# A change to a kernel

A Trainium2 kernel in raw Bass. Each change is traced through the code before it is run; then its result is given, and at the end why.

## The inputs

From the reference program:

~~~python
kernel_name = 'mk_flamingo_gated_d2_seqx_r4_9b6004'
~~~

The reference program's inputs, by name, type and shape:

~~~text
x: float32 [8, 256, 512]
ctx_2048: float32 [8, 256, 512]
g_xattn: float32 [2]
g_ffn: float32 [2]
L0_xattn_q_w: float32 [512, 512]
L0_xattn_q_b: float32 [512]
L0_xattn_k_w: float32 [512, 512]
L0_xattn_k_b: float32 [512]
L0_xattn_v_w: float32 [512, 512]
L0_xattn_v_b: float32 [512]
L0_xattn_k_img_w: float32 [512, 512]
L0_xattn_k_img_b: float32 [512]
L0_xattn_v_img_w: float32 [512, 512]
L0_xattn_v_img_b: float32 [512]
L0_xattn_o_w: float32 [512, 512]
L0_xattn_o_b: float32 [512]
L0_xattn_norm_q_w: float32 [512]
L0_xattn_norm_k_w: float32 [512]
L0_xattn_norm_k_img_w: float32 [512]
L0_ffn_w_gate: float32 [2048, 512]
L0_ffn_w_up: float32 [2048, 512]
L0_ffn_w_down: float32 [512, 2048]
L0_ffn_ln_weight: float32 [2048]
L1_xattn_Wq: float32 [512, 2048]
L1_xattn_Wk: float32 [512, 2048]
L1_xattn_Wv: float32 [512, 2048]
L1_xattn_Wo: float32 [2048, 512]
L1_ffn_ln1_w: float32 [512]
L1_ffn_ln2_w: float32 [512]
L1_ffn_kv_d_w: float32 [512, 128]
L1_ffn_q_d_w: float32 [512, 128]
L1_ffn_k_u_w: float32 [128, 256]
L1_ffn_v_u_w: float32 [128, 512]
L1_ffn_q_u_w: float32 [128, 256]
L1_ffn_rope_k_w: float32 [512, 256]
L1_ffn_rope_q_w: float32 [128, 256]
L1_ffn_o_w: float32 [512, 512]
L1_ffn_sh_gate: float32 [512, 256]
L1_ffn_sh_up: float32 [512, 256]
L1_ffn_sh_down: float32 [256, 512]
L1_ffn_r_gate: float32 [7, 512, 256]
L1_ffn_r_up: float32 [7, 512, 256]
L1_ffn_r_down: float32 [7, 256, 512]
L1_ffn_router_w: float32 [512, 7]
L1_ffn_router_b: float32 [7]
~~~

## The kernel

This version passes the check below. Parts that the changes do not touch are left out, as marked.

~~~python
from contextlib import ExitStack
import numpy as np
import concourse.bass as bass
from concourse import mybir
F32 = mybir.dt.float32
F32R = mybir.dt.float32r
BF16 = mybir.dt.bfloat16
ALU = mybir.AluOpType
AF = mybir.ActivationFunctionType
AX = mybir.AxisListType
WORDS = 53208
# ... lines 12 to 18 stand in the diff
        self.sem, self.val, self.at, self.lag = sem, val, at, lag
def flat(marks):
# ... lines 21 to 25 left out
class Queue:
    def __init__(self, sem, lag=0.0):
        self.sem, self.n, self.seen, self.todo, self.clock, self.lag, self.table = sem, 0, {}, [], 0.0, lag, None
    def wait(self, *after):
        last = {}
        for m in flat(after):
            if id(m.sem) not in last or last[id(m.sem)].val < m.val:
                last[id(m.sem)] = m
        for m in last.values():
            if self.seen.get(id(m.sem), 0) < m.val:
# ... lines 36 to 40 left out
        self.table = op.table or self.table
# ... lines 42 to 57 left out
class Op:
    def __init__(self, queue, length, emits, after, slot=None, flight=None, quiet=False, table=None):
        self.quiet, self.table = quiet, table
        self.queue, self.length, self.emits, self.slot, self.flight = queue, length, emits, slot, flight
        self.after = list(flat(after))
        self.ready = max([m.at + m.lag for m in self.after], default=0.0)
    def start(self):
        load = 1300.0 if self.table and self.table != self.queue.table else 0.0
        return max(self.queue.clock, self.ready) + load
    def now(self):
        return self.queue.put(self)
class Slot:
    def __init__(self, sem):
        self.sem, self.n = sem, 0
class Plan:
    def __init__(self):
        self.later, self.jobs = [], []
    def add(self, due, job, held=True, early=0.0):
# ... lines 76 to 114 left out
    def __init__(self, core, start, end):
        self.core, self.free, self.waiting, self.asked = core, [(start, end, [])], [], 0
    def find(self, words, low, high):
        best = None
        for i, (start, end, marks) in enumerate(self.free):
# ... lines 120 to 132 left out
    def take(self, words, due, low=0, high=WORDS):
# ... lines 134 to 145 left out
        _, begin, marks = found[0]
        rest = []
# ... lines 148 to 152 left out
        self.free = rest
        return begin, marks
    def give(self, begin, words, marks):
        self.free = sorted([*self.free, (begin, begin + words, list(flat(marks)))], key=lambda f: f[0])
class Ring:
    def __init__(self, items=(), marks=(), uses=None, memory=None):
        self.free, self.turn, self.left, self.memory, self.places = [(i, list(marks)) for i in items], 0, uses, memory, {}
    def add(self, item, places, marks):
        self.places[id(item)] = places
        self.back(item, marks)
    def take(self, turn=None, readers=1):
# ... lines 164 to 167 left out
        self.free = [f for f in self.free if f is not best]
# ... lines 169 to 185 left out
    def __init__(self, ring, item, free, readers):
        self.ring, self.item, self.free, self.readers, self.ends = ring, item, free, readers, []
    def done(self, *marks):
        self.ends += marks
        self.readers -= 1
        assert self.readers >= 0
        if not self.readers:
            self.ring.back(self.item, self.ends)
class Core:
    def __init__(self, nc, stack):
# ... lines 196 to 201 left out
        self.bank = [stack.enter_context(nc.psum_tensor(f"bank{i}", [128, 512], F32)) for i in range(8)]
        self.base = (nc.sbuf_base + 31) // 32 * 32
        stack.enter_context(nc.sbuf_tensor("memory", [128, WORDS], F32))
# ... lines 205 to 217 left out
    def new(self, shape, dt=F32):
        at = self.top
        self.top += self.words(shape, dt)
        assert self.top <= FIXED, self.top
        return self.tile(shape, dt, at)
    def ring(self, plan, due, uses, count, *specs, slots=0, step=0.0, within=(0, WORDS)):
        ring = Ring(uses=uses, memory=self.memory)
        for i in range(count):
            plan.add(due + i * step, self.grow(ring, due + i * step, specs, slots, within), held=False)
        return ring
    def grow(self, ring, due, specs, slots, within):
        item, places, free = [], [], []
# ... lines 230 to 239 left out
    def fixed(self, count, *specs):
        items = [tuple(self.new(*s) for s in specs) for _ in range(count)]
        return Ring([i[0] if len(i) == 1 else i for i in items])
    def sem(self, name):
        return self.stack.enter_context(self.nc.semaphore(name))
    def slots(self, n):
        self.names += n
        return [Slot(self.sem(f"dma{self.names - i}")) for i in range(n)]
    def engines_done(self):
        return [q.last() for q in (self.pe, self.act, self.dve, self.pool)]
    def arrival(self, start, n):
        self.bus = max(self.bus, start) + n / 360.0
        return self.bus + 910.0
    def load(self, slot, out, in_, *after):
        n = 4 * out.free_size() * out.partition_size()
        return Op(self.sp, 475.0, [lambda e: e.dma_start(out, in_)], after, slot, lambda now: self.arrival(now + 650.0, n))
    store = load
    def copy(self, out, in_, *after, scale=1.0, func=AF.Copy, bias=None, accum=None):
        more = {k: v for k, v in (("bias", bias), ("accum_out", accum)) if v is not None}
        return Op(self.act, 45.0 + 0.86 * out.free_size() + (95.0 if accum is not None else 0.0) + (100.0 if bias is not None else 0.0)
                  + (0.0 if isinstance(scale, float) else 85.0),
                  [lambda e: e.activation(out, in_, func, scale=scale, **more)], after, table=func if func in TABLES else None)
    def move(self, pairs, *after):
        act = [lambda e, o=o, i=i: e.activation(o, i, AF.Copy) for o, i in pairs]
        dve = [lambda e, o=o, i=i: e.tensor_copy(o, i) for o, i in pairs]
        return (Op(self.act, sum(45.0 + 0.86 * o.free_size() for o, _ in pairs), act, after),
                Op(self.dve, sum(70.0 + 1.05 * o.free_size() for o, _ in pairs), dve, after))
    def both(self, out, a, b, op, *after):
        return Op(self.dve, 70.0 + 1.05 * out.free_size(), [lambda e: e.tensor_tensor(out, a, b, op)], after)
    def join(self, out, a, b, op, *after):
        return self.both(out, a, b, op, *after), self.pool_both(out, a, b, op, *after)
    def scalars(self, out, a, s0, s1, op0, op1, *after, fast=False):
        more = () if op1 is None else (op1,)
        return Op(self.dve, 70.0 + (0.55 if fast else 1.1) * out.free_size() + 52.0 * sum(not isinstance(s, (float, type(None))) for s in (s0, s1)),
                  [lambda e: e.tensor_scalar(out, a, s0, s1, op0, *more)], after)
    def fused(self, out, a, s, b, op0, op1, *after):
        return Op(self.dve, 90.0 + 1.1 * out.free_size(),
                  [lambda e: e.scalar_tensor_tensor(out, a, s, b, op0, op1)], after)
    def reduce(self, out, in_, op, *after, **more):
        return Op(self.dve, 70.0 + 1.05 * in_.free_size(), [lambda e: e.tensor_reduce(out, in_, AX.X, op, **more)], after)
# ... lines 280 to 286 left out
    def op(self, queue, length, emit, *after):
        return Op(queue, length, [emit], after)
    def turns(self, pairs, ident, *after):
        emits = [lambda e, o=o, i=i: e.transpose(o, i, ident) for o, i in pairs]
        cols = sum(i.free_size() for _, i in pairs)
        return Op(self.pe, 0.86 * cols if ident.dtype == F32 else 5.0 * len(pairs) + 0.42 * sum(o.free_size() for o, _ in pairs), emits, after)
    def products(self, parts, *after):
        emits = [lambda e, p=p: e.matmul(p[0], p[1], p[2], start=p[3], stop=p[4]) for p in parts]
        return Op(self.pe, sum(0.5 * p[2].free_size() if p[1].dtype == F32 else 2.5 + 0.417 * max(p[2].free_size(), 192) for p in parts), emits, after)
def f32(ap):
    return ap.bitcast(F32)
def mm3(core, out, pairs, his, los, free, first=True, last=True, piece=4):
    hh = [[out, lh, rh, False, False] for lh, ll, rh, rl in pairs]
    rest = [[out, l, r, False, False] for lh, ll, rh, rl in pairs for l, r in ((lh, rl), (ll, rh))]
# ... lines 301 to 307 left out
def split(core, hi, lo, src, *after, near=False):
# ... lines 309 to 312 left out
    rest = core.join if near else core.both
    l = yield rest(lo, src, f32(hi), ALU.subtract, h, *after)
    return h, l
def split_in(core, hi, lo, src, load, piece, free):
    m = yield load
    his, los = [], []
    for i in range(0, hi.free_size(), piece):
        c = slice(i, min(i + piece, hi.free_size()))
        h, l = yield from split(core, hi[:, c], lo[:, c], src[:, c], m, free, near=True)
# ... lines 322 to 327 stand in the diff
    def __init__(self, core, A):
# ... lines 329 to 335 stand in the diff
        self.idb = core.new([128, 128], BF16)
        self.banks = Ring(range(8))
        graw = core.new([128, 4])
# ... lines 339 to 341 left out
        self.mhalf_ready = core.op(dve, 70.0, lambda e: e.memset(self.mhalf, -0.5)).now()
        zero = core.op(dve, 100.0, lambda e: e.memset(self.ident, 1.0)).now()
        one = core.op(pool, 300.0, lambda e: e.affine_select(
# ... lines 345 to 351 stand in the diff
        self.st, self.mv, self.ve, self.rs = t[:, 0:6], t[:, 6:8], t[:, 8:9], t[:, 9:10]
def layernorm(core, C, S, x, y, x_ready, free, eps=1e-5):
# ... lines 354 to 358 left out
    m = yield core.scalars(y, x, s.mv[:, 0:1], s.rs, ALU.subtract, ALU.mult, r, free, fast=True)
# ... lines 360 to 376 stand in the diff
        self.sums, self.sum_ready, self.rb_ready = {}, {}, {}
        self.d_loan, self.d_ready, self.s_ready, self.v_ready, self.o_ready, self.pt_ready = {}, {}, {}, {}, {}, {}
    def parts(self, b, n, t, x, done):
        core = self.core
# ... lines 381 to 395 left out
        core = self.core
        half = pair // 4
        slot = yield from self.s.take(8 * b + pair, 2)
        marks = []
# ... lines 400 to 423 left out
        core, C, n = self.core, self.C, 16 * b + h
# ... lines 425 to 432 left out
        slot, ready = self.s_ready[b, h // 2]
        bank = yield from self.banks.take()
        B = core.bank[bank.item]
# ... lines 436 to 459 left out
        pt = yield from self.pt.take(n)
        bank = yield from self.banks.take()
        B = core.bank[bank.item]
# ... lines 463 to 470 left out
        core, C = self.core, self.C
# ... lines 472 to 474 left out
        pts = [self.pt_ready[n + j] for j in range(4)]
        bank = yield from self.banks.take()
        B = core.bank[bank.item]
# ... lines 478 to 488 left out
        rb, rb_ready = self.rb_ready[4 * b + g]
# ... lines 490 to 492 left out
        bs = yield from self.bs.take(4 * b + g)
# ... lines 494 to 510 left out
        rb = yield from self.rb.take(g)
# ... lines 512 to 515 left out
def phase_a(core, C, A, plan, at, x_in, x_out, x_ready):
    pe, act, dve, pool = core.pe, core.act, core.dve, core.pool
    banks = C.banks
    def ring(when, uses, count, *specs, slots=0):
        return core.ring(plan, at(when), uses, count, *specs, slots=slots)
    W = {n: ring(-60 + i, 1, 1, ([128, 2048], F32R), ([128, 2048], F32R, F32), slots=1) for i, n in enumerate("qkvo")}
    raws = ring(-60, 16, 2, ([128, 512], F32), slots=1)
    xs = ring(-60, 16, 2, ([128, 512], F32), slots=1)
    ys = ring(-60, 34, 3, ([128, 512], F32))
# ... lines 525 to 528 left out
    H = Heads32(core, C, plan, at)
# ... lines 530 to 532 left out
    consts = core.slots(4)
    ready = {}
# ... lines 535 to 537 left out
        E0, (BIAS, SEL) = y1.item, bias.item
        rows = []
        for i, n in enumerate(("q_b", "q_b", "k_b", "k_b")):
            rows.append((yield core.load(consts[i], E0[32 * i:32 * i + 1, :], A[n], y1.free)))
        zero = []
# ... lines 543 to 547 left out
        his = []
        for r in (0, 32, 64, 96):
            his.append((yield core.copy(BIAS[r:r + 1, :], E0[r:r + 1, :], rows, zero)))
        los = []
# ... lines 552 to 569 left out
        hi, lo, raw, slot = w.item
        load = core.load(slot, raw, A["w" + n].rearrange("p k n -> p (k n)"), w.free)
        his, los = yield from split_in(core, hi, lo, raw, load, 512, w.free)
# ... lines 573 to 575 left out
        X, slot = x.item
# ... lines 577 to 580 left out
        bank = yield from banks.take()
        B = core.bank[bank.item]
# ... lines 583 to 591 left out
        r, slot = raw.item
# ... lines 593 to 596 left out
    def project(b, n, t):
        src = ("ln" if n == "q" else "ctx", b, t)
# ... lines 599 to 602 left out
        bank = yield from banks.take()
        B = core.bank[bank.item]
# ... lines 605 to 608 left out
        if n != "v":
            yield lambda: "bias" in ready
            bias, marks = ready["bias"]
            BIAS, SEL = bias.item
# ... lines 613 to 617 left out
        bank, m = yield from project(b, n, t)
        ps = core.bank[bank.item][:, :]
# ... lines 620 to 637 left out
        bank, m = yield from project(b, "v", t)
# ... lines 639 to 641 left out
        X, slot, _ = x.item
# ... lines 643 to 655 left out
        bank = yield from banks.take()
        B = core.bank[bank.item]
# ... lines 658 to 663 left out
        X, _, slot = x.item
# ... lines 665 to 690 left out
    def __init__(self, core, C, A, plan, due, step):
        self.core, self.C = core, C
        self.T = core.nc.dram_tensor("ternary", (3, 128, 16, 512), BF16, kind="Internal").ap()
        self.raws = core.ring(plan, due, 99, 2, ([128, 512], F32), slots=1)
        self.outs = core.ring(plan, due, 48, 2, ([128, 512], BF16), slots=1)
        self.stored, self.factor, self.sums, self.scale = {}, {}, {i: [] for i in range(3)}, {}
        src = [A[n].rearrange("p a b -> p (a b)").rearrange("p (j n) -> p j n", n=512) for n in ("w_gate", "w_up", "w_down")]
        for n in range(96):
            i, j = n // 16 % 3, n % 16
            plan.add(due + n * step, (self.magnitude if n < 48 else self.convert)(src[i], i, j), held=False)
        for i in range(3):
            plan.add(due + (16 * i + 16) * step, self.mean(i), held=False)
    def magnitude(self, src, i, j):
        core, C = self.core, self.C
        raw = yield from self.raws.take()
        r, slot = raw.item
# ... lines 707 to 711 left out
        core, C = self.core, self.C
# ... lines 713 to 717 left out
        bank = yield from C.banks.take()
        B = core.bank[bank.item]
# ... lines 720 to 723 left out
        self.scale[i] = yield core.op(core.dve, 70.0, lambda e: e.reciprocal(C.scale[:, i:i + 1], C.mean[:, i:i + 1]), w)
        self.factor[i] = yield core.scalars(C.mean[:, i:i + 1], C.mean[:, i:i + 1], 1.0 / 127, None, ALU.mult, None, self.scale[i])
    def convert(self, src, i, j):
        core, C = self.core, self.C
# ... lines 728 to 730 left out
        r, slot = raw.item
        t, st = out.item
# ... lines 733 to 742 left out
    banks = C.banks
    def ring(when, uses, count, *specs, slots=0, step=0.0):
        return core.ring(plan, at(when), uses, count, *specs, slots=slots, step=at(step) - at(0.0))
    T = {(i, j): ring(-3.0 + 0.01 * i, 1, 1, ([128, 4, 512], BF16)) for i in range(3) for j in range(4)}
    xs = ring(-4.0, 16, 16, ([128, 512], F32), slots=1, step=0.25)
    ys = ring(-4.0, 16, 2, ([128, 512], F32))
    yb = ring(-3.9, 16, 2, ([128, 512], BF16))
    xq = ring(-3.9, 16, 2, ([128, 512], BF16))
    sg = ring(-2.0, 64, 3, ([128, 512], F32))
# ... lines 752 to 754 left out
    hb = ring(-0.9, 16, 2, ([128, 2048], BF16), step=0.1)
    hq = ring(-0.8, 16, 2, ([128, 2048], BF16), step=0.1)
    small = core.fixed(4, ([128, 16], F32))
    stats = Ring([Stats(core) for _ in range(2)])
    ld_w, ld_t = core.slots(1), core.slots(12)
    ready = {}
# ... lines 761 to 771 left out
        bank = yield from banks.take()
        B = core.bank[bank.item][:, :].bitcast(BF16)[:, 0:128 * n]
# ... lines 774 to 780 left out
        X, slot = x.item
        m = yield core.load(slot, X, x_in[t * 128:(t + 1) * 128, :], x.free, x_ready[t])
        st = yield from stats.take(t)
        Y = yield from ys.take(t)
        sm = yield from small.take(t, 1)
        S, y, fr = sm.item, Y.item, sm.free
# ... lines 787 to 806 left out
        S, h = sm.item, ready["h", t]
# ... lines 808 to 830 left out
        u, S, fr, hl = ready["u", t], sm.item, sm.free, ready["h", t]
# ... lines 832 to 891 left out
def phase_c(core, C, A, plan, at, x_kept, x_out, x_ready):
    SCALE = float(128) ** -0.5
    banks = C.banks
    def ring(when, uses, count, *specs, slots=0, step=0.0):
        return core.ring(plan, at(when), uses, count, *specs, slots=slots, step=at(step) - at(0.0))
# ... lines 897 to 899 left out
    HALVES = [([128, 512], F32R), ([128, 512], F32R, F32)] * 4
# ... lines 901 to 1055 left out
    def project(i, t):
# ... lines 1057 to 1067 left out
        x, xm = x_kept[2 * b + t]
# ... lines 1069 to 1093 left out
def phase_d(core, C, A, plan, at, x_in, x_ready, h_out, out, h_ready, out_ready, sh):
    act, dve, pool = core.act, core.dve, core.pool
    banks = C.banks
    SCALE = -float(32) ** -0.5
    def ring(when, uses, count, *specs, slots=0, within=(PLACE_E, WORDS - SIZE_E)):
        return core.ring(plan, at(when), uses, count, *specs, slots=slots, within=within)
    def pairs(when, uses, count, shape, **more):
# ... lines 1101 to 1114 stand in the diff
    fs = ring(-20, 32, 3, ([128, 16, 32], F32), **soon)
    ras = ring(-20, 32, 2, ([128, 16, 16], F32), ([128, 16, 16], F32), **soon)
    MASK = core.new([128, 256])
# ... lines 1118 to 1126 stand in the diff
    ROT = core.new([128, 2, 2, 16])
# ... lines 1128 to 1134 stand in the diff
        m = yield core.load(consts[0], l1.item, A["ln1"].partition_broadcast(128), l1.free)
        ready["l1"] = l1, m
        ready["rot"] = yield core.load(consts[1], ROT, A["rot"])
        m = yield core.load(consts[3], RWR, A["router_w"].rearrange("p k n -> p (k n)"))
        ready["rw"] = yield from split(core, *RW, RWR, m)
        ready["rb"] = yield core.load(consts[4], RB, A["router_b"].partition_broadcast(128))
    def late():
# ... lines 1142 to 1149 stand in the diff
        m = yield core.load(consts[2], l2.item, A["ln2"].partition_broadcast(128), l2.free)
        ready["l2"] = l2, m
    def weights(n):
        w = yield from W[n].take(None, 8 if n in ("kvd", "qd") else 16)
        both, raw, slot = w.item
        load = core.load(slot, raw[:, 1], A[{"gu": "sh_gu", "dn": "sh_d"}.get(n, n)].rearrange("p k n -> p (k n)"), w.free)
        his, los = yield from split_in(core, both[:, 0], both[:, 1], raw[:, 1], load, 512, w.free)
# ... lines 1157 to 1159 left out
    def times(out, n, lhs, marks, free, swap=False):
        yield lambda: ("w", n) in ready
        w, wh, wl = ready["w", n]
        his, los = marks
# ... lines 1164 to 1264 left out
    def finish(b, t):
        rows = slice(b * 256 + t * 128, b * 256 + (t + 1) * 128)
        yield lambda: all((b, g) in H.o_ready for g in range(4)) and ("w", "ow") in ready and "l2" in ready
        x = yield from xrs.take(2 * b + t)
        X, slot, st = x.item
        xm = yield core.load(slot, X, x_in[rows, :], x.free, x_ready[2 * b + t])
# ... lines 1271 to 1282 left out
        d = yield core.fused(X, Y.item, C.gate[:, 3:4], X, ALU.mult, ALU.add, h, xm, C.gate_ready)
        Z, slot = z.item
        l2, lm = ready["l2"]
# ... lines 1286 to 1292 stand in the diff
        else:
            sx = yield core.store(st, out[rows, :], X, d)
# ... lines 1295 to 1314 left out
    def shared(b, t):
        rows = slice(b * 256 + t * 128, b * 256 + (t + 1) * 128)
        yield lambda: ("ht", b, t) in ready
        (ht, h, l), (x, xm) = ready["ht", b, t], ready["x", b, t]
        bank = yield from banks.take()
        B = core.bank[bank.item]
        m = yield from times(B[:, :], "gu", [[p[:, k * 128:(k + 1) * 128] for p in ht.item] for k in range(4)], (h, l), bank.free)
# ... lines 1322 to 1329 stand in the diff
        B = core.bank[bank.item]
        m = yield core.turns([(B[:, k * 128:(k + 1) * 128], S[:, k * 128:(k + 1) * 128]) for k in range(2)], C.ident, g, bank.free)
        sg.done(m)
        h, l = yield from split(core, *hs.item, B[:, 0:256], m, hs.free)
        bank.done(l)
        bank = yield from banks.take()
        B = core.bank[bank.item]
# ... lines 1337 to 1343 stand in the diff
        out_ready[2 * b + t] = s
    plan.add(at(-29), constants())
    plan.add(at(5), late())
    for b in range(8):
# ... lines 1348 to 1361 left out
        for g in range(4):
            plan.add(at(w + 4 * g + 3.4), H.invert(4 * b + g))
            plan.add(at(w + 4 * g + 3.5), H.group(b, g))
# ... lines 1365 to 1370 stand in the diff
    I32, U32 = mybir.dt.int32, mybir.dt.uint32
    banks = C.banks
    def ring(when, uses, count, *specs, slots=0):
        return core.ring(plan, at(when), uses, count, *specs, slots=slots, within=(0, PLACE_E))
    def pairs(when, uses, count, shape):
# ... lines 1376 to 1397 stand in the diff
        _, free = yield from core.memory.take(SIZE_E, due, at, at + SIZE_E)
        his, los = [], []
        for i, (src, o, n) in enumerate(((A["r_gu"][x], 0, 2048), (A["r_d"][x], 4096, 1024))):
            raw, o = core.tile([128, n], F32, at + o + n), x * SIZE_E + o
            load = core.load(ld_w[2 * x + i], raw, src.rearrange("p k n -> p (k n)"), free)
# ... lines 1403 to 1406 left out
    def products(out, lhs, at, off, n, first, last, *after):
        def rhs(o):
            if at:
                return WE[:, bass.ds(at["at"] + o, 512)]
            w = sh["gu" if o < 4096 else "dn"][0].item[0].rearrange("p i n -> p (i n)")
            return w[:, o % 4096:o % 4096 + 512]
# ... lines 1413 to 1419 stand in the diff
        if tile is not None:
            yield Op(core.pe, 250.0, [lambda e: where.update(at=e.value_load(EXP[0:1, tile:tile + 1], min_val=0, max_val=6 * SIZE_E))],
# ... lines 1422 to 1428 stand in the diff
        hb = yield from hs.take()
        bank = yield from banks.take()
        B = core.bank[bank.item]
        lh, ll = ([p[:, k * 128:(k + 1) * 128] for k in range(4)] for p in xt.item)
        yield products(B[:, :], lh, where, 0, 4, True, False, h, his, bank.free)
# ... lines 1434 to 1441 stand in the diff
        bank = yield from banks.take()
        B = core.bank[bank.item]
# ... lines 1444 to 1454 left out
        return bank, m
    def shared(T):
# ... lines 1457 to 1470 stand in the diff
        out_ready[T] = s
    def routed(s):
# ... lines 1473 to 1486 stand in the diff
        a = yield Op(pool, 1040.0, [lambda e: e.indirect_dma_start(
            out, bass.IndirectOffsetOnAxis(ids, 0), o.item[0], None, compute_op=ALU.add)], [y, before], added, lambda now: core.arrival(now + 1300.0, 2 ** 18))
        o.done(a)
# ... lines 1490 to 1499 stand in the diff
        one = yield core.op(pool, 100.0, lambda e: e.memset(LOW, 1.0))
        low = yield core.op(pool, 200.0, lambda e: e.affine_select(
# ... lines 1502 to 1504 left out
        u = yield core.op(pool, 200.0, lambda e: e.affine_select(
            U, U, [[1, 128]], ALU.is_gt, 0.0, base=0, channel_multiplier=-1), u1)
        nth = []
# ... lines 1508 to 1537 stand in the diff
            for s in shape:
                n *= s
            at_.append(at_[-1] + n)
# ... lines 1541 to 1547 stand in the diff
        pj, pe = bcast(PR, 2, [128, 2, 7, 7]), bcast(PR, 3, [128, 2, 7, 7])
        g = yield core.both(GT, pj, pe, ALU.is_gt, p, free)
# ... lines 1550 to 1564 left out
        q = yield core.both(Q, SEL, bcast(V.rearrange("p t x -> p (t x)"), 1, [128, 2, 14]), ALU.mult, v, sel, free)
        vi = yield core.reduce(VI, Q.rearrange("p i (t x) -> p (i t) x", t=2), ALU.add, q, free)
# ... lines 1567 to 1602 stand in the diff
        f = yield core.scalars(FL, FL, MAGIC, None, ALU.subtract, None, f)
# ... lines 1604 to 1619 stand in the diff
    plan.add(at(-6.0), tiles(), held=False, early=300.0)
    for x in range(7):
# ... lines 1622 to 1626 left out
def build(nc, A, out):
    with ExitStack() as root:
        core = Core(nc, root)
        C = Common(core, A)
        def dram(name, shape):
            return nc.dram_tensor(name, shape, F32, kind="Internal").ap()
# ... lines 1633 to 1639 stand in the diff
        phase_b(core, C, A, plan, when(350.0, 13.0), x1, r1, ternary, k2)
        phase_c(core, C, A, plan, when(565.0, 7.2), k2, x3, r3)
# ... lines 1642 to 1661 left out
def rows(w):
    return np.ascontiguousarray(w.reshape(-1, 128, w.shape[1]).transpose(1, 0, 2))
def rotation():
# ... lines 1665 to 1667 left out
    both = np.stack([np.concatenate([cos, cos], 1), np.concatenate([-sin, sin], 1)], 1)
# ... lines 1669 to 1703 left out
def kernel(**inputs):
# ... lines 1705 to 1708 left out
    for name, a in arrange(inputs).items():
        arrays[f"in_{name}_dram"] = a
        A[name] = nc.dram_tensor(f"in_{name}_dram", a.shape, mybir.dt.from_np(a.dtype), kind="ExternalInput").ap()
# ... lines 1712 to 1715 left out
~~~

## The check

Each version is built for the chip and then run in the instruction-level simulator with its race detector on. The run must end, and the outputs must be finite and agree with the reference within bounds. A version can fail by a data race, a semaphore race, a deadlock, NaN or inf, wrong values, a read of memory that it has not written, or a refusal by the build. The simulator fills memory that was never written with NaN and refuses most reads of bytes that still belong to an earlier tile. The race detector takes semaphore waits and drains, with what follows from them, as order. Queue order serves between TensorE's matmuls and transposes, except in the row-tile case below; on another engine it does not order a compute instruction's write after an earlier compute instruction's read, whatever the distance. It also counts as data races, when nothing orders them, two engines on one PSUM bank and 32-partition quadrant, reads included; two matmuls from different row tiles of one tiling mode into one bank and quadrant; and two Pool instructions in which different Q7 cores both read or both write the same 16 partitions, the cores being counted from each operand's start partition. A wait on an engine's compute instruction covers its earlier compute instructions. Most reads of SBUF or PSUM bytes last written under another tensor's name are refused, padding included.

## Change 1, to the kernel above

~~~diff
--- before.py
+++ after.py
@@ -12,7 +12,7 @@
 FIXED = 2008
 SIZE_E = 6144
 PLACE_E = WORDS - 7 * SIZE_E
-TABLES = AF.Exp, AF.Silu, AF.Sigmoid, AF.Tanh
+TABLES = AF.Exp, AF.Silu
 MAGIC = 1.5 * 2.0 ** 23
 class Mark:
     def __init__(self, sem, val, at, lag=0.0):
@@ -322,6 +322,10 @@
         his.append(h)
         los.append(l)
     return his, los
+def swiglu(core, tmp, out, bank, m, *free):
+    t = yield core.copy(tmp, bank[:, 0:256], m, *free, func=AF.Tanh, scale=0.5)
+    t = yield core.fused(tmp, tmp, 1.0, bank[:, 0:256], ALU.add, ALU.mult, t)
+    return (yield core.both(out, tmp, bank[:, 256:512], ALU.mult, t, *free))
 def bcast(ap, axis, shape):
     return ap.unsqueeze(axis).to_broadcast(shape)
 class Common:
@@ -329,7 +333,7 @@
         dve, act, pool = core.dve, core.act, core.pool
         self.ident = core.new([128, 128])
         self.identr = core.new([128, 128], F32R)
-        self.gate, self.gate8 = core.new([128, 4]), core.new([128, 1])
+        self.gate, self.gate16 = core.new([128, 4]), core.new([128, 1])
         self.mhalf = core.new([128, 4])
         self.sums, self.mean, self.scale = core.new([128, 3, 17]), core.new([128, 3]), core.new([128, 3])
         self.lg, self.lg_ready = core.new([128, 16, 8]), {}
@@ -345,7 +349,7 @@
             self.ident, self.ident, [[-1, 128]], ALU.is_equal, 0.0, base=0, channel_multiplier=1), zero).now()
         self.ident_ready = [one, core.copy(self.identr, self.ident, one).now(), core.copy(self.idb, self.ident, one).now()]
         self.gate_ready = core.copy(self.gate, graw, m1, m2, func=AF.Tanh).now()
-        self.gate8_ready = core.scalars(self.gate8, self.gate[:, 3:4], 0.125, None, ALU.mult, None, self.gate_ready).now()
+        self.gate16_ready = core.scalars(self.gate16, self.gate[:, 3:4], 0.0625, None, ALU.mult, None, self.gate_ready).now()
 class Stats:
     def __init__(self, core):
         t = core.new([128, 10])
@@ -360,17 +364,17 @@
     S.done(m)
     return m
 class Heads32:
-    def __init__(self, core, C, plan, at, causal=None, within=(0, WORDS), small=(0, WORDS), soon=(0, WORDS)):
+    def __init__(self, core, C, plan, at, causal=None, within=(0, WORDS), soon=(0, WORDS), pts=6):
         self.core, self.C, self.banks, self.causal = core, C, C.banks, causal
         def ring(when, uses, count, *specs, within=within):
             return core.ring(plan, at(when), uses, count, *specs, within=within)
         self.d = {(n, half): ring(-14 + half, 8, 1, ([128, 2, 8, 3, 32], F32R), within=soon) for half in range(2) for n in "qk"}
         self.s = ring(-5, 64, 3, ([96, 512], F32R), ([96, 512], F32R), within=soon)
         self.e = ring(-2, 128, 3, ([128, 512], F32), within=soon)
-        self.pt = ring(-1.9, 128, 6, ([128, 512], F32))
+        self.pt = ring(-1.9, 128, pts, ([128, 512], F32))
         self.v = ring(-1.8, 8, 2, ([128, 2, 512], F32))
-        self.bs = ring(-1.7, 32, 1, ([128, 256], F32), within=small)
-        self.rb = ring(-1.7, 32, 1, ([128, 2, 4, 32], F32), within=small)
+        self.bs = ring(-1.7, 32, 1, ([128, 256], F32))
+        self.rb = ring(-1.7, 32, 1, ([128, 2, 4, 32], F32))
         self.o = {g: ring(-1.6, 8, 1, ([128, 256], F32R), ([128, 256], F32R)) for g in range(4)}
         self.nm = core.fixed(4, ([128, 2], F32))
         self.sm = core.fixed(3, ([128, 2, 4], F32), ([128, 2, 4], F32))
@@ -1101,14 +1105,18 @@
         return ring(when, uses, count, (shape, F32R), (shape, F32R), **more)
     SIZE = {"kvd": (4, 128), "qd": (4, 128), "ku": (1, 256), "qu": (1, 512), "rk": (4, 256), "vu": (1, 512), "ow": (4, 512), "gu": (4, 512), "dn": (2, 512)}
     LAST = WORDS - SIZE_E
-    place = {"ow": (PLACE_E, LAST), "gu": (LAST, LAST + 4096), "dn": (LAST + 4096, WORDS)}
+    place, at_ = {"ow": (PLACE_E, LAST), "gu": (LAST, LAST + 4096), "dn": (LAST + 4096, WORDS)}, FIXED
+    for n, (k, c) in SIZE.items():
+        if n not in place:
+            place[n] = at_, at_ + 2 * k * c
+            at_ += 2 * k * c
     low, soon = {"within": (0, PLACE_E)}, {"within": (PLACE_E, WORDS - SIZE_E)}
     xs = ring(-30, 16, 2, ([128, 512], F32), slots=1, **soon)
     l1s = ring(-30, 1, 1, ([128, 512], F32), **soon)
-    ys = ring(-30, 16, 6, ([128, 512], F32))
+    ys = ring(-30, 16, 5, ([128, 512], F32))
     zs = ring(-30, 33, 2, ([128, 512], F32), slots=1)
     W = {n: ring(12 if n in ("gu", "dn") else -29 + i, 1, 1, ([128, 2, k * c], F32R, F32), slots=1,
-                 within=place.get(n, low["within"]))
+                 within=place[n])
          for i, (n, (k, c)) in enumerate(SIZE.items())}
     lns = pairs(-28, 8, 1, [128, 2, 4, 128], **soon)
     lats = pairs(-26, 8, 1, [128, 2, 256], **soon)
@@ -1118,9 +1126,9 @@
     zero = core.op(pool, 100.0, lambda e: e.memset(MASK, 0.0)).now()
     mask = core.op(pool, 300.0, lambda e: e.affine_select(
         MASK, MASK, [[-1, 256]], ALU.is_ge, 2.0 ** 126, base=128, channel_multiplier=1), zero).now()
-    H = Heads32(core, C, plan, at, within=(PLACE_E, WORDS - SIZE_E), small=(0, PLACE_E), soon=soon["within"], causal=(MASK, mask))
+    H = Heads32(core, C, plan, at, within=(PLACE_E, WORDS - SIZE_E), soon=soon["within"], causal=(MASK, mask), pts=5)
     xrs = ring(5, 16, 2, ([128, 512], F32), slots=2)
-    l2s = ring(5, 1, 1, ([128, 512], F32), **low)
+    l2s = ring(5, 1, 1, ([128, 512], F32))
     hts = pairs(8, 16, 2, [128, 512])
     sgs = ring(9, SOON, 1, ([128, 256], F32), **low)
     hss = pairs(9, SOON, 1, [128, 256])
@@ -1128,7 +1136,7 @@
     stats = Ring([Stats(core) for _ in range(2)])
     sums = core.fixed(4, ([128, 3], F32))
     RWR, RW, RB = core.new([128, 32]), (core.new([128, 32], F32R), core.new([128, 32], F32R)), core.new([128, 7])
-    consts = core.slots(7)
+    consts = core.slots(8)
     ready = {}
     def constants():
         l1 = yield from l1s.take(None, 16)
@@ -1142,8 +1150,8 @@
         z = yield from zs.take()
         m = yield core.op(dve, 350.0, lambda e: e.memset(z.item[0], 0.0), z.free)
         s = []
-        for i, t in enumerate((h_out, out)):
-            s.append((yield core.store(consts[5 + i], t[2048:2176, :], z.item[0], m)))
+        for i, (to, n) in enumerate(((h_out[2048:2176, 0:512], 512), (out[2048:2176, :], 512), (h_out[2048:2176, 512:520], 8))):
+            s.append((yield core.store(consts[5 + i], to, z.item[0][:, 0:n], m)))
         z.done(*s)
         h_ready["rest"] = s
         l2 = yield from l2s.take(None, 16)
@@ -1286,7 +1294,7 @@
         m = yield from rms(Z, Y.item, l2.item, lm, h, z.free)
         l2.done(m)
         Y.done(m, d)
-        s = yield core.store(slot, h_out[rows, :], Z, m)
+        s = yield core.store(slot, h_out[rows, 0:512], Z, m)
         h_ready[2 * b + t] = s
         if 2 * b + t < SOON:
             ready["x", b, t] = x, d
@@ -1322,8 +1330,7 @@
         ht.done(m)
         sg = yield from sgs.take()
         S = sg.item
-        s = yield core.copy(S, B[:, 0:256], m, sg.free, func=AF.Silu)
-        g = yield core.both(S, B[:, 256:512], S, ALU.mult, s)
+        g = yield from swiglu(core, S, S, B, m, sg.free)
         bank.done(g)
         hs = yield from hss.take()
         bank = yield from banks.take()
@@ -1337,7 +1344,7 @@
         m = yield from times(B[:, :], "dn", [[p[:, k * 128:(k + 1) * 128] for p in hs.item] for k in range(2)], (h, l), bank.free)
         hs.done(m)
         X, _, st = x.item
-        d = yield core.fused(X, B[:, :], C.gate8, X, ALU.mult, ALU.add, m, xm, C.gate8_ready)
+        d = yield core.fused(X, B[:, :], C.gate16, X, ALU.mult, ALU.add, m, xm, C.gate16_ready)
         bank.done(d)
         s = yield core.store(st, out[rows, :], X, d)
         x.done(s)
@@ -1365,6 +1372,7 @@
     for i, n in enumerate(SIZE):
         plan.add(at({"gu": -5.0, "dn": -4.0}.get(n, -30.0 + i)), weights(n))
 SOON = 4
+COLS = 7 * 16
 TILES = 38
 def phase_e(core, C, A, plan, at, h_in, out, h_ready, out_ready, sh, done):
     act, dve, pool = core.act, core.dve, core.pool
@@ -1376,22 +1384,29 @@
         return ring(when, uses, count, (shape, F32R), (shape, F32R))
     N = 16 - SOON + TILES
     WE = core.tile([128, 7 * SIZE_E], F32R, PLACE_E)
-    xs = ring(-18, N, 3, ([128, 512], F32), slots=3)
+    xs = ring(-18, N, 3, ([128, 520], F32), slots=2)
     xts = pairs(-18, N, 2, [128, 512])
     sgs = ring(-18, N, 2, ([128, 256], F32))
     hs = ring(-18, N, 2, ([128, 256], F32))
     hts = pairs(-18, N, 2, [128, 256])
     outs = ring(-18, N, 3, ([128, 512], F32), slots=2)
-    scratch = ring(-50, 10, 1, ([128, 392], F32), ([128, 16], BF16))
-    pays = core.fixed(2, ([128, 8], F32), ([128, 4], F32))
-    IDS, TAB = core.new([128, TILES]).bitcast(I32), core.new([128, TILES, 2])
+    scratch = ring(-50, 10, 1, ([128, 320], F32), ([128, 16], BF16))
+    picks = ring(-49.9, 16, 1, ([128, 2, 128], F32R), ([128, 2, COLS], F32R))
+    cols = ring(-49.8, 1, 1, ([128, 128], F32))
+    last = ring(-18.5, 1, 1, ([COLS, 128], F32), ([128, TILES], F32))
+    experts = ring(-18.5, TILES, 1, ([128, TILES, 7], F32))
+    scores = core.fixed(2, ([128, 2, 8], F32))
+    weigh = core.fixed(3, ([128, 8], F32))
+    IDS = core.new([128, TILES]).bitcast(I32)
     EXP = core.new([1, TILES]).bitcast(I32)
+    TAB = core.new([128, COLS])
     LOW, NTH = core.new([128, 7, 7]), core.new([128, 2, 14])
     ONE, U = core.new([128, 128], BF16), core.new([128, 128], BF16)
-    OFF, BASE, SF, ROW = core.new([128, 7]), core.new([128, 7]), core.new([128, TILES]), core.new([128, TILES])
-    table = core.nc.dram_tensor("places", (8 * 2048, 2), F32, kind="Internal").ap()
-    ld_w = core.slots(15)
-    scat, added = core.slots(4), core.slots(1)[0]
+    OFF, BASE, SF = core.new([128, 7]), core.new([128, 7]), core.new([128, TILES])
+    ROW, FREE, TOK = core.new([128, 1]), core.new([128, 1]), core.new([128, 16])
+    ld_w = core.slots(14)
+    st_w = core.slots(2)
+    added = core.slots(1)[0]
     ready = {"w": {}}
     def weights(x, due):
         at = PLACE_E + x * SIZE_E
@@ -1413,7 +1428,7 @@
         emits = [lambda e, k=k: e.matmul(out, lhs[k], rhs(off + k * 512), start=first and k == 0, stop=last and k == n - 1)
                  for k in range(n)]
         return Op(core.pe, 216.0 * n, emits, after)
-    def expert(X, m, tile, his, los):
+    def expert(X, m, k, tile, his, los):
         xt = yield from xts.take()
         bank = yield from banks.take()
         B, where = core.bank[bank.item], {}
@@ -1422,7 +1437,7 @@
                      [ready["exp"]], quiet=True)
         m = yield core.turns([(B[:, k * 128:(k + 1) * 128], X.item[0][:, k * 128:(k + 1) * 128]) for k in range(4)], C.ident,
                              m, bank.free, C.ident_ready)
-        X.done(m)
+        X.done(m, k)
         h, l = yield from split(core, *xt.item, B[:, :], m, xt.free)
         bank.done(l)
         sg = yield from sgs.take()
@@ -1434,8 +1449,7 @@
         yield products(B[:, :], ll, where, 0, 4, False, False, l)
         m = yield products(B[:, :], lh, where, 2048, 4, False, True, los)
         xt.done(m)
-        s = yield core.copy(sg.item, B[:, 0:256], m, sg.free, func=AF.Silu)
-        g = yield core.both(hb.item, B[:, 256:512], sg.item, ALU.mult, s, hb.free)
+        g = yield from swiglu(core, sg.item, hb.item, B, m, sg.free, hb.free)
         bank.done(g)
         sg.done(g)
         ht = yield from hts.take()
@@ -1457,14 +1471,14 @@
         rows = slice(T * 128, (T + 1) * 128)
         yield lambda: len(sh) == 2 and T in h_ready
         X = yield from xs.take()
-        m = yield core.load(X.item[3], X.item[0], h_in[rows, :], X.free, h_ready[T])
-        bank, m = yield from expert(X, m, None, *([*sh["gu"][i], *sh["dn"][i]] for i in (1, 2)))
+        m = yield core.load(X.item[2], X.item[0][:, 0:512], h_in[rows, 0:512], X.free, h_ready[T])
+        bank, m = yield from expert(X, m, None, None, *([*sh["gu"][i], *sh["dn"][i]] for i in (1, 2)))
         for w in sh.values():
             w[0].done(m)
         o = yield from outs.take()
         x, ld, st = o.item
         r = yield core.load(ld, x, out[rows, :], o.free, h_ready[T])
-        d = yield core.fused(x, core.bank[bank.item][:, :], C.gate8, x, ALU.mult, ALU.add, m, r, C.gate8_ready)
+        d = yield core.fused(x, core.bank[bank.item][:, :], C.gate16, x, ALU.mult, ALU.add, m, r, C.gate16_ready)
         bank.done(d)
         s = yield core.store(st, out[rows, :], x, d)
         o.done(s)
@@ -1473,14 +1487,21 @@
         mine = range(6 if s < 16 else 7)
         yield lambda: "rows" in ready and "exp" in ready and all(x in ready["w"] for x in mine)
         X = yield from xs.take()
-        m = yield gather(X.item[2], TAB[:, s, :], table, IDS[:, s:s + 1], 2 ** 10, X.free, ready["rows"], ready["routed", 7])
-        ids = TAB[:, s, 0:1].bitcast(U32)
-        m = yield gather(X.item[1], X.item[0], h_in, ids, 2 ** 18, m, X.free, [h_ready[T] for T in (*range(16), "rest")])
+        ids = IDS[:, s:s + 1].bitcast(U32)
+        m = yield Op(pool, 1040.0, [lambda e: e.indirect_dma_start(X.item[0], None, h_in, bass.IndirectOffsetOnAxis(ids, 0))],
+                     [X.free, ready["rows"], [h_ready[T] for T in (*range(16), "rest")], ready["weights"]], X.item[1],
+                     lambda now: core.arrival(now + 1300.0, 2 ** 18))
+        wt = yield from weigh.take()
+        W, x, E = wt.item, X.item[0], ready["experts"]
+        k = yield core.op(dve, 150.0, lambda e: e.tensor_tensor_reduce(
+            W[:, 0:7], x[:, 512:519], E.item[:, s, :], 1.0, 0.0, ALU.mult, ALU.add, W[:, 7:8]), m, wt.free, ready["rows"])
+        E.done(k)
         w = [ready["w"][x] for x in mine]
-        bank, m = yield from expert(X, m, s, [v[0] for v in w], [v[1] for v in w])
+        bank, m = yield from expert(X, m, k, s, [v[0] for v in w], [v[1] for v in w])
         o = yield from outs.take()
-        y = yield core.copy(o.item[0], core.bank[bank.item][:, :], m, o.free, scale=TAB[:, s, 1:2])
+        y = yield core.copy(o.item[0], core.bank[bank.item][:, :], m, k, o.free, scale=W[:, 7:8])
         bank.done(y)
+        wt.done(y)
         yield lambda: s == 0 or ("add", s - 1) in ready
         yield lambda: all(T in out_ready for T in range(16))
         before = [ready["add", s - 1]] if s else [[out_ready[T] for T in range(16)], h_ready["rest"]]
@@ -1490,10 +1511,6 @@
         ready["add", s] = a
         if s == TILES - 1:
             done.append(a)
-    def gather(slot, to, src, rows, size, *after):
-        rows = rows.bitcast(U32)
-        return Op(pool, 1040.0, [lambda e: e.indirect_dma_start(to, None, src, bass.IndirectOffsetOnAxis(rows, 0))], after, slot,
-                  lambda now: core.arrival(now + 1300.0, size))
     def do(emit, *after, n=14):
         return core.op(dve, 70.0 + 1.05 * n, emit, *after)
     def constants():
@@ -1508,30 +1525,27 @@
         for i in range(2):
             nth.append((yield do(lambda e, i=i: e.memset(NTH[:, i, :], float(i)))))
         r = yield from scratch.take()
-        R = r.item[0]
-        marks = []
-        for tile, times, n, by in ((OFF, 2.0 ** 18, 7, 0), (SF, 1.0, TILES, 0), (ROW, 1.0, TILES, 16)):
-            t = R[:, 0:tile.free_size()]
-            marks.append((yield core.op(pool, 200.0, lambda e, t=t, n=n, by=by: e.iota(
-                t.bitcast(I32), [[1, n]], base=0, channel_multiplier=by), marks, r.free)))
+        ready["col"] = yield from cols.take()
+        R, COL = r.item[0], ready["col"].item
+        marks = [ready["col"].free]
+        for tile, times, n, base, by in ((OFF, 2048.0, 7, 0, 0), (SF, 1.0, TILES, 0, 0), (COL, 1.0, 128, 0, 0), (ROW, 1.0, 1, 0, 1),
+                                         (FREE, 1.0, 1, 2048, 1), (TOK, 1.0, 16, -2048, 1)):
+            t = R[:, 0:n]
+            marks.append((yield core.op(pool, 200.0, lambda e, t=t, n=n, base=base, by=by: e.iota(
+                t.bitcast(I32), [[128 if n == 16 else 1, n]], base=base, channel_multiplier=by), marks, r.free)))
             marks.append((yield do(lambda e, t=t, tile=tile, times=times: e.tensor_scalar(
                 tile, t.bitcast(I32), times, None, ALU.mult), marks, n=n)))
-        E = R[:, 0:256].rearrange("p (a c) -> p a c", c=2)
-        i1 = yield core.op(pool, 300.0, lambda e: e.iota(
-            E[:, :, 0].bitcast(I32), [[0, 128]], base=2048, channel_multiplier=1), marks)
-        i2 = yield core.op(pool, 300.0, lambda e: e.memset(E[:, :, 1], 0.0), marks)
-        z = yield core.store(ld_w[14], table.rearrange("(x p s) c -> p x (s c)", x=8, p=128),
-                             R[:, 0:256].rearrange("p (x a) -> p x a", x=8), i1, i2)
-        r.done(z)
+        r.done(*marks)
+        zero = yield do(lambda e: e.memset(TAB, 0.0), n=COLS)
         base = yield do(lambda e: e.tensor_copy(BASE, OFF), marks)
         ready["const"] = [low, ones, u, nth, marks, base]
-        ready["off"], ready["places"] = marks, [z]
+        ready["off"], ready["tab"], ready["weights"] = marks, zero, []
     def route(b):
         yield lambda: all(T in C.lg_ready for T in (2 * b, 2 * b + 1))
         yield lambda: "const" in ready and (not b or ("off", b - 1) in ready)
         r = yield from scratch.take()
         R, S01 = r.item[0], r.item[1][:, 0:14]
-        free, const = r.free, ready["const"]
+        free, const, COL = r.free, ready["const"], ready["col"].item
         at_ = [0]
         def tmp(*shape):
             n = 1
@@ -1541,7 +1555,7 @@
             t, d = R[:, at_[-2]:at_[-1]], "abc"[:len(shape)]
             return t.rearrange(f"p ({' '.join(d)}) -> p {' '.join(d)}", **dict(zip(d, shape))) if len(d) > 1 else t
         GT, EQ, PR, RANK, V = tmp(2, 7, 7), tmp(2, 7, 7), tmp(2, 7), tmp(14), tmp(2, 7)
-        SEL, Q, VI, F, W2, SUM = tmp(2, 14), tmp(2, 14), tmp(4), tmp(4), tmp(2, 2), tmp(2)
+        SEL, Q, VI, F, PL, VAL, SUM = tmp(2, 14), tmp(2, 14), tmp(4), tmp(4), tmp(2, 2), tmp(2, 2), tmp(2)
         p = yield core.copy(PR, C.lg[:, 2 * b:2 * b + 2, 0:7], [C.lg_ready[T] for T in (2 * b, 2 * b + 1)], free, func=AF.Exp, scale=-1.0)
         p = yield core.scalars(PR, PR, 1.0, None, ALU.add, None, p)
         p = yield do(lambda e: e.reciprocal(PR, PR), p, n=28)
@@ -1567,36 +1581,50 @@
         f = yield core.scalars(F, VI, 1.0 / 128, -0.5 + 1.0 / 256, ALU.mult, ALU.add, vi, free)
         f = yield core.scalars(F, F, MAGIC, None, ALU.add, None, f)
         f = yield core.scalars(F, F, MAGIC, None, ALU.subtract, None, f)
-        w = yield core.fused(VI, F, -128.0, VI, ALU.mult, ALU.add, f)
-        w = yield core.fused(VI, VI, 16.0, F, ALU.mult, ALU.add, w)
-        a = yield from pays.take()
-        PAY, ADR = a.item[0].rearrange("p (i t c) -> p i t c", i=2, t=2), a.item[1].bitcast(I32)
-        adr = yield do(lambda e: e.tensor_copy(ADR, VI), w, a.free)
-        ids = yield core.op(pool, 150.0, lambda e: e.iota(
-            PAY[:, :, :, 0].bitcast(I32), [[0, 2], [128, 2]], base=256 * b, channel_multiplier=1), a.free)
-        q = yield core.both(Q, SEL, bcast(PR.rearrange("p t x -> p (t x)"), 1, [128, 2, 14]), ALU.mult, vi, p)
-        w = yield core.reduce(W2, Q.rearrange("p i (t x) -> p i t x", t=2), ALU.add, q, free)
-        t = yield core.both(SUM, W2[:, 0, :], W2[:, 1, :], ALU.add, w, free)
-        t = yield do(lambda e: e.reciprocal(SUM, SUM), t)
-        t = yield core.scalars(SUM, SUM, C.gate8, None, ALU.mult, None, t, C.gate8_ready)
-        w = yield core.both(PAY[:, :, :, 1], W2, bcast(SUM, 1, [128, 2, 2]), ALU.mult, t, a.free)
-        r.done(w, adr)
-        marks = []
-        for j in range(4):
-            i, t = divmod(j, 2)
-            slot = scat[j]
-            marks.append((yield Op(pool, 1040.0, [lambda e, i=i, t=t: e.indirect_dma_start(
-                table, bass.IndirectOffsetOnAxis(ADR[:, 2 * i + t:2 * i + t + 1].bitcast(U32), 0), PAY[:, i, t, :], None)],
-                [adr, w, ids, ready["places"]], slot, lambda now: now + 1700.0)))
-        a.done(*marks)
-        ready["places"] = marks
-        ready["routed", b] = marks
+        w = yield core.fused(PL.rearrange("p i t -> p (i t)"), F, -128.0, VI, ALU.mult, ALU.add, f)
+        v = yield core.both(VAL, bcast(TOK[:, 2 * b:2 * b + 2], 1, [128, 2, 2]), PL, ALU.subtract, w, const)
+        bank = yield from banks.take()
+        B = core.bank[bank.item]
+        for i in range(2):
+            pick = yield from picks.take(2 * b + i)
+            L, P = pick.item
+            o = yield core.both(L, bcast(COL, 1, [128, 2, 128]), bcast(PL[:, i, :], 2, [128, 2, 128]), ALU.is_equal, w, const, pick.free)
+            ps = []
+            for t in range(2):
+                ps.append((yield core.scalars(P[:, t, :], COL[:, 0:COLS], F[:, 2 * i + t:2 * i + t + 1], VAL[:, i, t:t + 1],
+                                              ALU.is_equal, ALU.mult, f, v, const, pick.free)))
+            m = yield core.products([(B[:, 0:COLS], L[:, t, :], P[:, t, :], i == t == 0, i == t == 1) for t in range(2)], o, ps, bank.free)
+            pick.done(m)
+        ready["tab"] = yield core.both(TAB, TAB, B[:, 0:COLS], ALU.add, m, ready["tab"])
+        bank.done(ready["tab"])
+        ready["routed", b] = True
+        sc = yield from scores.take()
+        W = sc.item[:, :, 0:7]
+        x = yield core.fused(W, RANK.rearrange("p (t x) -> p t x", t=2), 2.0, PR, ALU.is_lt, ALU.mult, k, sc.free)
+        y = yield core.reduce(SUM, W, ALU.add, x, free)
+        y = yield do(lambda e: e.reciprocal(SUM, SUM), y)
+        x = yield core.fused(W, W, C.gate16, bcast(SUM, 2, [128, 2, 7]), ALU.mult, ALU.mult, y, C.gate16_ready)
+        r.done(x, ready["tab"])
+        st = []
+        for t in range(2):
+            rows = slice(256 * b + 128 * t, 256 * b + 128 * t + 128)
+            st.append((yield core.store(st_w[t], h_in[rows, 512:519], W[:, t, :], x)))
+        sc.done(*st)
+        ready["weights"] = ready["weights"] + st
     def tiles():
         yield lambda: all(("routed", b) in ready for b in range(8))
         r = yield from scratch.take()
-        R, free = r.item[0], r.free
-        N, FL, TE, X49, S = R[:, 0:7], R[:, 8:15], R[:, 16:23], R[:, 24:73].rearrange("p (a b) -> p a b", a=7), R[:, 24:24 + TILES]
-        GE, EF = R[:, 80:80 + 7 * TILES].rearrange("p (s x) -> p s x", x=7), R[:, 348:348 + TILES]
+        R, free, COL = r.item[0], r.free, ready["col"].item
+        N, FL, TE, X49, S = R[:, 0:7], R[:, 8:15], R[:, 16:23], R[:, 24:73].rearrange("p (a b) -> p a b", a=7), R[:, 80:80 + TILES]
+        EF = R[:, 120:120 + TILES]
+        es = yield from experts.take(None, TILES)
+        GE = es.item
+        la = yield from last.take()
+        TABT, OH = la.item
+        bank = yield from banks.take()
+        B = core.bank[bank.item]
+        m = yield core.turns([(B[0:COLS, 0:128], TAB)], C.ident, ready["tab"], bank.free, C.ident_ready)
+        tt = yield core.move([(TABT, B[0:COLS, 0:128])], m, la.free)
         n = yield core.both(N, OFF, BASE, ALU.subtract, ready["off"], free)
         f = yield core.scalars(FL, N, 1.0 / 128, 127.0 / 128 - 0.5 + 1.0 / 256, ALU.mult, ALU.add, n, free)
         f = yield core.scalars(FL, FL, MAGIC, None, ALU.add, None, f)
@@ -1604,16 +1632,23 @@
         x = yield core.both(X49, bcast(FL, 1, [128, 7, 7]), LOW, ALU.mult, f, free)
         t = yield core.reduce(TE, X49, ALU.add, x, free)
         t = yield core.both(TE, TE, FL, ALU.add, t)
-        g = yield core.both(GE, bcast(SF, 2, [128, TILES, 7]), bcast(TE, 1, [128, TILES, 7]), ALU.is_ge, t, free)
+        g = yield core.both(GE, bcast(SF, 2, [128, TILES, 7]), bcast(TE, 1, [128, TILES, 7]), ALU.is_ge, t, es.free)
         x = yield core.reduce(EF, GE, ALU.add, g, free)
         g = yield core.both(GE, GE, bcast(FL, 1, [128, TILES, 7]), ALU.mult, x)
         g = yield core.reduce(S, GE, ALU.add, g)
-        g = yield core.fused(S, EF, 2048.0, S, ALU.mult, ALU.subtract, g)
-        g = yield core.both(S, S, ROW, ALU.add, g)
-        ready["rows"] = yield do(lambda e: e.tensor_copy(IDS, S), g, n=38)
-        x = yield core.scalars(EF, EF, 6.0, float(SIZE_E), ALU.min, ALU.mult, g)
+        g = yield core.fused(S, EF, 16.0, S, ALU.mult, ALU.subtract, g)
+        g = yield core.both(S, S, SF, ALU.add, g)
+        o = yield core.scalars(OH, S, ROW, None, ALU.is_equal, None, g, la.free)
+        m = yield core.products([(B[:, 128:128 + TILES], TABT, OH[0:COLS, :], True, True)], o, tt)
+        la.done(m)
+        i = yield core.scalars(IDS, B[:, 128:128 + TILES], FREE, None, ALU.add, None, m)
+        bank.done(i)
+        e = yield core.both(GE, bcast(EF, 2, [128, TILES, 7]), bcast(COL[:, 0:7], 1, [128, TILES, 7]), ALU.is_equal, g)
+        ready["col"].done(e)
+        x = yield core.scalars(EF, EF, 6.0, float(SIZE_E), ALU.min, ALU.mult, e)
         ready["exp"] = yield do(lambda e: e.tensor_copy(EXP, EF[0:1, :]), x, n=38)
-        r.done(ready["exp"], ready["rows"])
+        r.done(ready["exp"], i)
+        ready["experts"], ready["rows"] = es, [i, e]
     plan.add(at(-49.0), constants(), held=False)
     for b in range(8):
         plan.add(at(-47.0 + 5.0 * b), route(b), held=False, early=300.0 if b == 7 else 0.0)
@@ -1633,7 +1668,7 @@
         def when(start, unit):
             return lambda u: start + unit * u
         plan = Plan()
-        x1, x3, h4 = dram("x1", (2048, 512)), dram("x3", (2048, 512)), dram("h4", (2176, 512))
+        x1, x3, h4 = dram("x1", (2048, 512)), dram("x3", (2048, 512)), dram("h4", (2176, 520))
         r1, k2, r3, r4, r5, sh, done = {}, {}, {}, {}, {}, {}, []
         phase_a(core, C, A, plan, when(0.0, 2.7), A["x"], x1, r1)
         ternary = Ternary(core, C, A, plan, 40.0, 2.7)
~~~

### Trace

1. The diff, hunk by hunk.
- `TABLES` loses Sigmoid and Tanh.
- New `swiglu` writes `tmp`, then `out`, from one PSUM bank.
- `gate8` becomes `gate16` (0.0625).
- `Heads32` gets `pts` and loses `small`.
- Phase D places its six small weights from FIXED on and shortens rings. `consts` grows to 8 slots, and `h_out` is stored in column ranges of a 520-wide tensor.
- Phase E has new rings `picks`, `cols`, `last`, `experts`, `scores`, `weigh`; `xs` is [128,520] with 2 slots; `st_w` is two semaphores; the DRAM table and `scat` go.
- `expert` takes `k`; `routed` gathers 520-wide rows and forms a weight with `tensor_tensor_reduce`.
- `route` builds TAB by matmul and stores scores to `h_in[rows, 512:519]`; `tiles` makes IDS from TAB.
- `h4` becomes (2176, 520).

2. `swiglu`: does the factor come out right? tanh(g/2)+1 times g is 2·silu(g). Every consumer is linear after it, and 0.125 becomes 0.0625. Shared paths use `C.gate16`; routed scores use `W * C.gate16 * 1/SUM`. The values agree. Each vector instruction takes one PSUM input, as the Trainium skill's PSUM page requires. `bank.done(g)` follows the last read, and each step waits on the one before.

3. Placement in phase D. The unplaced weights take 1024+1024+512+1024+2048+1024 = 6656 words, from 2008 to 8664, below PLACE_E = 53208−43008 = 10200. `dn` fills 51160 to 53208 exactly. No overlap is visible.

4. Fixed memory. Removed: pays 24, TAB 76, ROW 38, together 138 words. Added: scores 32, weigh 24, TAB 112, ROW 1, FREE 1, TOK 16, together 186. Growth is 48 words, before any rounding in `words`, with FIXED unchanged. The other fixed tiles are partly left out, so the total cannot be formed.

5. Scratch in `route`: 98+98+14+14+14+28+28+4+4+4+4+2 = 312 of 320. In `tiles`, EF ends at 158. Both fit.

6. Arithmetic of the table. OFF is x·2048, so F = 16x + tile and PL = V − 128F. VAL = token − 2048 − PL, at least −2175. The product puts VAL at row PL, column F of TAB; FREE adds 2048 + p, giving the token. An empty cell gives 2048 + p, a rest row whose eight extra columns are stored as zeros. For a tile past the end EF = 7, S ≥ 112, no OH row below COLS matches, and the id is again a rest row. That holds if F32R keeps 12 significant bits; the Trainium skill does not say.

7. PSUM in `route` and `tiles`. `route` starts with `i == t == 0` and stops at `i == t == 1`: one group, one bank. In `tiles` the transpose goes to columns 0–127; `tt` copies it, and the product into columns 128–165 waits on `o, tt`. Its start flag clears bits, not data, and the copy is done by then. It closes.

8. New slots in `xs`: `X.item` is (tile, slot, slot); `shared` uses item[2], `routed` item[1]. Each reuse waits on X.free, whose marks follow the load. `consts[5..7]` are used once each. In `shared`, k is None and reaches `X.done(m, k)`; `flat` is left out, so its treatment of None is not shown.

9. `st_w`: who orders one use after the last? `st_w = core.slots(2)`, and each `route(b)` issues `core.store(st_w[t], h_in[rows, 512:519], W[:, t, :], x)`. For t = 0: b = 0 raises the semaphore to 16, b = 1 to 32, b = 2 to 48, b = 7 to 128. The store's only wait is x, on the DVE. Does x of b = 1 wait on b = 0's store? It waits on `sc.free`, and `scores` has two items, so b = 1 takes the second, never used. `ready["weights"]` is only appended to, and as a list it is first waited on at the gather. `ready["tab"]`, scratch and picks carry compute marks. No printed wait names the mark of store 0 before store 1.

10. What waits on it? At b = 2, `sc.free` holds the marks of b = 0, so the DVE waits for st_w[0] ≥ 16 before it overwrites W. By then store 1 may be in flight on that semaphore. The Trainium skill's DMA page says completion is not FIFO on an issuing engine, and that two DMAs in flight on one semaphore let a wait pass on a mixture of their increments. So ≥ 16 could be met partly by b = 1, if nothing orders the two stores. The same would then hold at b = 3 with ≥ 32 against store 2, whose issue follows the b = 0 wait but no wait on the mark of b = 1; b = 7 has the same shape.

11. Does the queue close it? Lines 42–57, where an Op with a slot is put, are left out. `Slot` holds only `sem, n`. The removed block had explicit order: each scatter waited on `ready["places"]`, the marks of the previous batch on the same `scat[j]`. That wait went away, and `st_w` has no counterpart. Elsewhere slots are used once, sit in ring items freed by marks that follow their own DMA, or are chained like `added`. The printed lines leave the race open.

12. `ready["weights"]` at the gather: `ready["routed", b]` is set before the stores, but `tiles` needs scratch, released only after x of b = 7. Its long chain follows, while the two stores need x alone. The order is likely rather than enforced in the printed lines.

13. Who writes column 519? Rows below 2048 get 0:512 and 512:519; only rest rows get 512:520. The gather `indirect_dma_start(X.item[0], None, h_in, ...)` moves all 520 columns, so one never-written word per token row comes into X. The reduce uses 512:519, so it reaches no result. Whether copying it alone is refused cannot be settled here.

14. Weighing. Arithmetic, banks and placement hold up. The semaphore reuse arises at b = 1 and is waited on at b = 2, before any gather; the unwritten column comes later. The forecast is a semaphore race on `st_w`, unless the unseen put orders each slot's uses.

Verdict before the run: it fails with a semaphore race (chance of passing: 37 in 100).

### Result

The version produced NaN or inf.

~~~text
NonfiniteError: h4 has 128 nan elements, 0.19230769230769232% of the runs that the gather moves
~~~

## Trying a fix

Step 13 found it: column 519 of token rows is never written, yet the gather moves all 520. One gather's 128 rows give 128 NaN of 66560 elements, 0.1923%. The scores' store must supply column 519. Steps 9 to 11's `st_w` reuse is mended too.

~~~diff
--- before.py
+++ after.py
@@ -1396,5 +1396,5 @@
     last = ring(-18.5, 1, 1, ([COLS, 128], F32), ([128, TILES], F32))
     experts = ring(-18.5, TILES, 1, ([128, TILES, 7], F32))
-    scores = core.fixed(2, ([128, 2, 8], F32))
+    scores = Ring([(core.new([128, 2, 8]), core.slots(2)) for _ in range(2)])
     weigh = core.fixed(3, ([128, 8], F32))
     IDS = core.new([128, TILES]).bitcast(I32)
@@ -1406,5 +1406,4 @@
     ROW, FREE, TOK = core.new([128, 1]), core.new([128, 1]), core.new([128, 16])
     ld_w = core.slots(14)
-    st_w = core.slots(2)
     added = core.slots(1)[0]
     ready = {"w": {}}
@@ -1600,5 +1599,7 @@
         ready["routed", b] = True
         sc = yield from scores.take()
-        W = sc.item[:, :, 0:7]
+        WT, to = sc.item
+        W = WT[:, :, 0:7]
+        z = yield do(lambda e: e.memset(WT[:, :, 7:8], 0.0), sc.free)
         x = yield core.fused(W, RANK.rearrange("p (t x) -> p t x", t=2), 2.0, PR, ALU.is_lt, ALU.mult, k, sc.free)
         y = yield core.reduce(SUM, W, ALU.add, x, free)
@@ -1609,5 +1610,5 @@
         for t in range(2):
             rows = slice(256 * b + 128 * t, 256 * b + 128 * t + 128)
-            st.append((yield core.store(st_w[t], h_in[rows, 512:519], W[:, t, :], x)))
+            st.append((yield core.store(to[t], h_in[rows, 512:520], WT[:, t, :], x, z)))
         sc.done(*st)
         ready["weights"] = ready["weights"] + st
~~~

Every token row now gets columns 512 to 519, the last a zero, and the store waits for that memset. Each scores item owns two slots, whose next store follows the wait on the last through `sc.free` and x. The cost is two semaphores more, while the smaller `xs` and the dropped `scat` freed some; no SBUF is added. Wrong values from F32R places or a race behind the NaN remain possible. Chance of passing: 77 in 100.

The patched version passed the check.

The run confirms that giving column 519 a written zero cures the NaN; the patched version was not run on a chip. The whole change is kept. The other part of the patch, two semaphores for each `scores` item in place of `st_w`, guesses at how left-out lines 42–57 put a store. It is not proven necessary, and it takes two more semaphores.

## Why change 1 failed

The rule comes from the check's text and the message: memory never written holds NaN, and the gather's data are tested as they are moved, whether or not a result uses them.

Before the change the rows of `h_out` were 512 wide, and `core.store(slot, h_out[rows, :], Z, m)` wrote each token row whole, so a gather of whole rows met no gap.

On a chip nothing would be harmed: column 519 would hold stale bytes, the reduce reads `x[:, 512:519]`, the turns read columns 0 to 511, and no printed line of `routed` or `expert` uses the last column. Only the checker objects (not run on a chip).

The trace in hindsight. Step 13 found the word but left its refusal open with "cannot be settled here". The check's wording settles more than that: memory never written is NaN, and NaN or a read of unwritten memory fails a version. The store to `512:519` against the `[128, 520]` gather tile, with no writer of column 519 in token rows, was the stronger evidence.

Step 14's forecast was wrong: it ranked the unwritten word below steps 9 to 11, whose race on `st_w` was built on the absence of a printed wait while lines 42–57 are left out. The first run did not report that race, and the patched version removed `st_w` together with the unwritten word, so its pass does not show that the reuse was a fault. The totals in steps 3, 4 and 5 recount correctly.

To carry over. When a DRAM row is widened and then gathered whole, list the writer of every column for each class of rows. A padding word that no result reads still fails this check if the gather moves it unwritten.
